# A change to a kernel

A Trainium2 kernel in raw Bass. Each change is traced through the code before it is run; then its result is given, and at the end why.

## The inputs

From the reference program:

~~~python
kernel_name = 'mk_vit_tower_d1_tok_img768_r4_37714f'
~~~

The reference program's inputs, by name, type and shape:

~~~text
x: float32 [64, 3, 112, 112]
L0_tok_ln1_g: float32 [3840]
L0_tok_ln1_b: float32 [3840]
L0_tok_w1: float32 [3840, 192]
L0_tok_b1: float32 [192]
L0_tok_ln2_g: float32 [960]
L0_tok_ln2_b: float32 [960]
L0_tok_w2: float32 [960, 192]
L0_tok_b2: float32 [192]
L0_attn_ln_g: float32 [192]
L0_attn_ln_b: float32 [192]
L0_attn_qw: float32 [192, 192]
L0_attn_qb: float32 [192]
L0_attn_kw: float32 [192, 192]
L0_attn_kb: float32 [192]
L0_attn_vw: float32 [192, 192]
L0_attn_vb: float32 [192]
L0_attn_inw: float32 [576, 192]
L0_attn_inb: float32 [576]
L0_attn_mow: float32 [192, 192]
L0_attn_mob: float32 [192]
L0_attn_ow: float32 [192, 192]
L0_attn_ob: float32 [192]
L0_ffn_norm1_w: float32 [192]
L0_ffn_norm1_b: float32 [192]
L0_ffn_qkv_w: float32 [576, 192]
L0_ffn_qkv_b: float32 [576]
L0_ffn_proj_w: float32 [192, 192]
L0_ffn_proj_b: float32 [192]
L0_ffn_norm2_w: float32 [192]
L0_ffn_norm2_b: float32 [192]
L0_ffn_w_gate: float32 [192, 8]
L0_ffn_W1: float32 [8, 192, 768]
L0_ffn_b1: float32 [8, 768]
L0_ffn_W2: float32 [8, 768, 192]
L0_ffn_b2: float32 [8, 192]
~~~

## The kernel

This version passes the check below. Parts that the changes do not touch are left out, as marked.

~~~python
from contextlib import ExitStack
import concourse.bass as bass
from concourse import mybir
F32 = mybir.dt.float32
BF16 = mybir.dt.bfloat16
I32 = mybir.dt.int32
U32 = mybir.dt.uint32
ALU = mybir.AluOpType
ACT = mybir.ActivationFunctionType
X = mybir.AxisListType.X
P = 128
B = 64
G = 7
T = G * G
D = 192
H2 = D // 2
# ... lines 17 to 20 left out
KC = CELL * CELL * CH // P
PATCH = 5 * CELL * CELL * CH
WAVE = PATCH // 4
NA = 7 * B
NB = 6 * B
# ... lines 26 to 29 left out
FRONT = 3
AH = 12
AHD = D // AH
NP = B // 2
E = 8
HID = 768
HC = HID // P
# ... lines 37 to 42 stand in the diff
UNIT_AT = [(1, 2, 16), (2, 1, 16), (3, 0, 32)]
C_ID = 0
C_MK = C_ID + P
# ... lines 46 to 49 left out
C_EPS = C_NH + 2
C_EI = C_EPS + 2
C_VAL = C_EI + E
C_ER = C_VAL + 2
# ... lines 54 to 60 stand in the diff
            if not full and not 0 <= t - lag < n:
                return None
            return (t - lag, (u - lag) % unroll, k + (u - lag) // unroll)
        return item
    first = -(-(depth - 1) // unroll)
    last = n // unroll
    for t in range(first * unroll):
        slot(at(t, t // unroll, t % unroll, False))
    with eng.Fori(first, last) as k:
        for u in range(unroll):
            slot(at(unroll * k + u, k, u, True))
    for t in range(last * unroll, n + depth - 1):
        slot(at(t, t // unroll, t % unroll, False))
class Windows:
    def __init__(self, nc, ctx, sb, sem, A, const, ones, xnT, wqkv, colg, mowT, owT, hall, base_d, h2_d, pe1, pt1, pp, s):
        self.nc, self.const, self.xnT, self.wqkv, self.colg, self.mowT, self.owT = nc, const, xnT, wqkv, colg, mowT, owT
        self.hall, self.base_d, self.h2_d, self.pe1, self.pt1, self.pp, self.s = hall, base_d, h2_d, pe1, pt1, pp, s
        own = ExitStack()
        self.stg = sb("stg", [H2 + 1, 2, 2, 3, P], to=own)
        self.qkv = sb("qkv", [P, 2, 3, 3 * D], to=own)
        self.prod = sb("prod", [P, 3, 3, D], to=own)
        self.sc = sb("sc", [P, 3, 3, WH], to=own)
        self.ex = sb("ex", [P, 3, 3, WH], to=own)
        self.mx = sb("mx", [P, 3, WH], to=own)
        self.ob = sb("ob", [P, 3, D], to=own)
        self.oT = sb("oT", [H2, 2, 3 * P], to=own)
        self.gall = sb("gall", [H2, 2, POS, B], to=own)
        self.g12 = sb("g12", [H2, 2, 15, B], to=own)
        self.accT = sb("accT", [H2, 2, 2 * TT, B], to=own)
        self.st3 = sb("st3", [H2 + 1, 2, 2, P], to=own)
        own.close()
        self.stg_set, self.stg_used, self.qkv_mm, self.qkv_out, self.qkv_free = sem("stg_set"), sem("stg_used"), sem("qkv_mm"), sem("qkv_out"), sem("qkv_free")
        self.w_sc, self.w_ex, self.w_o, self.o_T, self.o_out = sem("w_sc"), sem("w_ex"), sem("w_o"), sem("o_T"), sem("o_out")
        self.so_mm, self.so_out, self.pooled, self.gelu_set, self.acc_set = sem("so_mm"), sem("so_out"), sem("pooled"), sem("gelu_set"), sem("acc_set")
        self.st3_set, self.st3_used, self.mix_mm, self.h2_set = sem("st3_set"), sem("st3_used"), sem("mix_mm"), sem("h2_set")
    def gpsimd(self, pool):
# ... lines 97 to 99 left out
        def slot(item):
            if (it := item(0)):
                i, u, _ = it
                pool.wait_ge(self.stg_used, i + 1)
                for h in range(2):
                    src = xnT[:, h, bass.ds(FRONT + 6 * i, 6), :].rearrange("p (w s) b -> p s w b", s=3)
# ... lines 106 to 108 left out
        def mix(item):
            i, u, _ = item(0)
# ... lines 111 to 114 left out
    def tensor(self, pe):
        nc, mm = self.nc, self.nc.tensor.matmul
        pe1, pt1, pp, stg = self.pe1, self.pt1, self.pp, self.stg
        ident = self.const[:, C_ID:C_ID + P]
# ... lines 119 to 129 left out
        def slot(item):
            a, c = item(0), item(2)
            if c:
                i, u, _ = c
# ... lines 134 to 139 left out
            if a:
                i, u, _ = a
                pe.wait_ge(self.stg_set, i + 1)
                qkv(i, u, 0)
            if c:
                i, u, _ = c
# ... lines 146 to 151 left out
            if a:
                i, u, _ = a
# ... lines 154 to 157 left out
        def mix(item):
            i, u, _ = item(0)
# ... lines 160 to 165 left out
    def scalar(self, act):
        nc = self.nc
        pe1, pt1, pp, gall, colg = self.pe1, self.pt1, self.pp, self.gall, self.colg
# ... lines 169 to 174 left out
        def slot(item):
            a, b, c = item(0), item(1), item(2)
            if c:
                i, u, _ = c
# ... lines 179 to 182 left out
            if c:
                i, u, _ = c
                act.wait_ge(self.so_mm, i + 1)
                for m in range(2):
                    dst = gall[:, m, bass.ds(6 * i, 6), :].rearrange("p (w s) b -> p s w b", s=3)
# ... lines 188 to 192 left out
            if b:
                i, u, _ = b
# ... lines 195 to 202 left out
    def vector(self, dve):
        nc, v, xnT, qkv, prod = self.nc, self.nc.vector, self.xnT, self.qkv, self.prod
        dve.wait_ge(self.s["xh_out"], 25)
        for src, dst, n in ((FRONT, FRONT + 48, 15), (FRONT + 48, FRONT + 63, 3)):
# ... lines 207 to 219 left out
        def slot(item):
            if not (it := item(1)):
                return
            i, u, _ = it
# ... lines 224 to 228 left out
            sc, ex, mx = self.sc, self.ex, self.mx
# ... lines 230 to 266 left out
        def mix(item):
            i, u, _ = item(0)
            dve.wait_ge(self.mix_mm, i + 1)
            row = self.hall[:, bass.ds(i, 1), :].rearrange("p o d -> p (o d)")
            v.tensor_tensor(row, row, self.pp[:, u, 0:D], ALU.add).then_inc(self.h2_set, 1)
        run_slots(dve, TT, 1, mix)
    def sync(self, sp, bs_st, last):
        for n in range(4):
            sp.wait_ge(bs_st[n], 112)
        sp.dma_start(self.hall[:, 0:TT], self.base_d.rearrange("(i t) b d -> (t b) i d", t=2)).then_inc(self.s["base_ld"], 16)
        for g in range(5):
            sp.wait_ge(self.h2_set, 5 * g + 5)
            for q in range(2):
                dst = self.h2_d.rearrange("b (i t) d -> t b i d", t=2)[q, :, 5 * g:5 * g + 5, :]
# ... lines 281 to 296 stand in the diff
        self.st = sb("st", [P, 32], to=own)
        self.bn = sb("bn", [P, 2, 6], to=own)
        self.xh2 = sb("xh2", [P, D], to=own)
# ... lines 300 to 302 left out
        self.vbd = sb("vbd", [P, 2, 6, 2 * (AHD + 1)], to=own)
        self.pm = sb("pm", [P, AH, B], to=own)
        self.mx2 = sb("mx2", [P, AH], to=own)
# ... lines 306 to 313 stand in the diff
        self.i8 = sb("i8", [P, E], U32, to=own)
        self.idx = sb("idx", [P, 2], to=own)
# ... lines 316 to 363 stand in the diff
                g.tensor_tensor(st[:, 2:3], st[:, 1:2], eps, ALU.add)
                pool.drain()
                g.tensor_tensor(st[:, 2:3], st[:, 2:3], mhalf, ALU.pow)
# ... lines 367 to 373 left out
                g.tensor_tensor(st[:, 3:4], st[:, 3:4], mhalf, ALU.pow).then_inc(self.a_r, 1)
            if c:
                i = c[0]
                pool.wait_ge(self.c_var, i + 1)
                g.tensor_tensor(st[:, 8:9], st[:, 7:8], eps, ALU.add)
                pool.drain()
                g.tensor_tensor(st[:, 8:9], st[:, 8:9], mhalf, ALU.pow).then_inc(self.c_r, 1)
# ... lines 381 to 410 stand in the diff
        dve.wait_ge(self.s["h2_st"], 160)
        dve.drain()
        v.memset(self.pm[:], 0.0)
        v.memset(self.vbd[:], 0.0)
        dve.drain()
        v.memset(self.vbd[0:T, :, :, AHD:AHD + 1], 1.0)
        v.memset(self.vbd[B:B + T, :, :, 2 * AHD + 1:2 * AHD + 2], 1.0)
        v.memset(self.acc[:], 0.0)
        v.memset(self.xT2[H2:H2 + 1, 1], 1.0)
# ... lines 420 to 429 stand in the diff
            return t[:, bass.ds(i, 1), :].rearrange("p o d -> p (o d)")
        def stats(src, k, bnk):
            v.bn_stats(self.bn[:, bnk], src)
# ... lines 433 to 451 stand in the diff
                    for h in range(2):
                        k = pp[0:H2, 1, h * P + m * B:h * P + m * B + T].unsqueeze(1).to_broadcast([H2, 6, T])
                        last = v.tensor_tensor(self.kbd[:, m, h], k, const[0:H2, C_KM:C_KM + 6].unsqueeze(2).to_broadcast([H2, 6, T]), ALU.mult)
                last.then_inc(self.a_k, 1)
# ... lines 456 to 504 stand in the diff
                dve.drain()
                v.tensor_tensor(t[:, 1:3], self.oh[:], t[:, 0:1].to_broadcast([P, 2, E]), ALU.mult)
# ... lines 507 to 525 stand in the diff
        dve.drain()
        v.tensor_scalar(cnt256, cnt, 1 / ROWS, None, ALU.mult)
        dve.drain()
# ... lines 529 to 538 left out
        dve.drain()
        v.tensor_tensor(ge, js.unsqueeze(2).to_broadcast([P, NT, E]), cum.unsqueeze(1).to_broadcast([P, NT, E]), ALU.is_ge)
        dve.drain()
# ... lines 542 to 613 stand in the diff
                    last = f(self.xT2[0:H2, h], pt1[0:H2, 0, h * P:(h + 1) * P], ACT.Identity, bias=colg[:, h, 4:5], scale=colg[:, h, 3:4])
                last.then_inc(self.a_xT, 1)
            if n1 is not None:
                act.wait_ge(self.b_pv, n1)
                for m in range(2):
                    for e in range(2):
                        src = pp[m * B:m * B + T, 0, 256:256 + D].rearrange("p (h e d) -> p h e d", e=2, d=AHD)[:, :, e]
                        last = f(self.vbd[e * B:e * B + T, m, :, e * (AHD + 1):e * (AHD + 1) + AHD], src, ACT.Copy)
                last.then_inc(self.a_v, 1)
# ... lines 623 to 629 stand in the diff
            i, u, h = b
            act.wait_ge(self.e_T, i + 1)
            f(self.xsT[:].rearrange("p h n -> p (h n)"), pt1[0:H2, 0, :], ACT.Copy).then_inc(self.e_xT, 1)
        def hidden(item):
# ... lines 634 to 636 left out
            act.wait_ge(self.y_free, i + 1)
# ... lines 638 to 643 left out
            act.drain().then_inc(self.e_free, 1)
# ... lines 645 to 648 left out
    def tensor(self, pe):
        nc, mm, T_, pe1, pt1, pp = self.nc, self.nc.tensor.matmul, self.nc.tensor.transpose, self.pe1, self.pt1, self.pp
        ident, const = self.const[:, C_ID:C_ID + P], self.const
# ... lines 652 to 658 stand in the diff
                pe.wait_ge(self.b_on, n2)
                for m in range(2):
                    for h in range(2):
# ... lines 662 to 673 stand in the diff
                pe.wait_ge(self.a_k, n1)
                for g in range(2):
                    for m in range(2):
                        for h in range(2):
                            rows = H2 + h
                            mm(pp[0:H2, g, m * P:(m + 1) * P], self.wqk[0:rows, h, g * D + m * H2:g * D + (m + 1) * H2],
                               self.xT2[0:rows, h], start=(h == 0), stop=(h == 1))
# ... lines 681 to 686 stand in the diff
                    last = T_(pe1[:, n // 4, (n % 4) * P:(n % 4 + 1) * P], self.pm[:, 2 * n:2 * n + 2].rearrange("p h k -> p (h k)"), ident)
                last.then_inc(self.b_pT, 1)
            if n3 is not None:
                pe.wait_ge(self.c_out, n3 + 1)
                mm(pe1[:, 2, 256:256 + D], self.onT[0:H2, 0], self.wproj[0:H2, 0], start=True, stop=False)
                mm(pe1[:, 2, 256:256 + D], self.onT[:, 1], self.wproj[:, 1], start=False, stop=True).then_inc(self.c_proj, 1)
            if n5 is not None:
                pe.wait_ge(self.d_out, n5 + 1)
                for h in range(2):
                    last = mm(pe1[:, 3, 256:256 + E], self.xnT2[:, h], self.wgate[:, h], start=(h == 0), stop=(h == 1))
                last.then_inc(self.d_lg, 1)
            if n2 is not None:
                pe.wait_ge(self.b_pTo, n2 + 1)
                pe.wait_ge(self.a_v, n2 + 1)
# ... lines 701 to 705 left out
            if n0 is not None:
                pe.wait_ge(self.a_x, n0 + 1)
                pe.wait_ge(self.a_xT, n0)
# ... lines 709 to 717 stand in the diff
                pe.wait_ge(self.b_on, n2 + 1)
                pe.wait_ge(self.c_var, n2)
# ... lines 720 to 726 stand in the diff
        def expert(item):
            if (b := item(2)):
                i, u, h = b
                pe.wait_ge(self.e_xT, i + 1)
                for n in range(HC):
                    if n % 2 == 0:
                        pe.wait_ge(self.e_g, 3 * i + n // 2 + 1)
                    for m in range(2):
                        last = mm(pe1[:, n // 2, (n % 2) * ROWS:(n % 2 + 1) * ROWS], self.w1[:, u, m, n * P:(n + 1) * P], self.xsT[:, m], start=(m == 0), stop=(m == 1))
                    if n % 2:
                        last.then_inc(self.e_h, 1)
            if (a := item(1)):
                i, u, h = a
                pe.wait_ge(self.e_w[u], 48 * h + 48)
                pe.wait_ge(self.e_xT, i)
                for k in range(2):
                    for n in range(2):
                        last = T_(pt1[0:H2, 0, n * ROWS + k * P:n * ROWS + (k + 1) * P], self.xs[:, u, k, n * H2:(n + 1) * H2], ident)
                last.then_inc(self.e_T, 1)
            if (c := item(3)):
                i, u, h = c
                pe.wait_ge(self.e_g, 3 * i + 6)
                pe.wait_ge(self.e_w2[u], 32 * h + 32)
                pe.wait_ge(self.y_free, i + 1)
                for k in range(2):
                    for n in range(HC):
                        last = mm(pp[:, u, k * D:(k + 1) * D], self.hT[:, u, n, k * P:(k + 1) * P], self.w2[:, u, n], start=(n == 0), stop=(n == HC - 1))
                last.then_inc(self.e_y, 1)
        run_slots(pe, NT, 5, expert)
    def sync(self, sp):
        A, hall = self.A, self.hall
        sp.wait_ge(self.init, 2)
        for dst, src in ((self.wqk[0:H2], A["qkvT"]), (self.wqk[H2:H2 + 1, 1], A["qkvb"]), (self.wproj[0:H2], A["projT"]),
                         (self.wproj[H2:H2 + 1, 1], A["projb"]), (self.wgate[:], A["wgate"]), (self.n2[:, 0], A["n2"][0:1].to_broadcast([P, D])),
                         (self.n2[:, 1], A["n2"][1:2].to_broadcast([P, D]))):
            sp.dma_start(dst, src).then_inc(self.hw_ld, 16)
        for q in range(2):
            src = self.h2_d.rearrange("(i q) t d -> q t i d", q=2)[q, 0:T]
            for g in range(2):
                sp.dma_start(hall[q * B:q * B + T, 16 * g:16 * g + 16], src[:, 16 * g:16 * g + 16]).then_inc(self.h_ld, 16)
        sp.dma_start(self.xs_d[E * R:E * R + ROWS].rearrange("(k p) d -> p k d", k=2), self.zero[:]).then_inc(self.zero_st, 16)
        sp.wait_ge(self.meta_set, 1)
# ... lines 769 to 783 stand in the diff
            if b:
                i, u, h = b
                e = sp.value_load(self.meta[0:1, 0, bass.ds(i, 1)], min_val=0, max_val=E - 1)
# ... lines 787 to 802 stand in the diff
    with ctx:
        def sem(name):
            return ctx.enter_context(nc.semaphore(name))
        def ps(name, shape):
            return ctx.enter_context(nc.psum_tensor(name, shape, F32))
        def sb(name, shape, dt=F32, to=None):
            return (to or ctx).enter_context(nc.sbuf_tensor(name, shape, dt))
        def dram(name, shape, dt=F32):
# ... lines 811 to 818 stand in the diff
        xnT = sb("xnT", [H2, 2, FRONT + POS, B])
        wqkv = sb("wqkv", [H2 + 1, 2, 3 * D])
        colg = sb("colg", [H2, 2, 5])
# ... lines 822 to 854 left out
        pe1 = ps("pe1", [P, 4, 512])
        pt1 = ps("pt1", [P, 2, 512])
        pp = ps("pp", [P, 2, 512])
        c_ld, w_ld, w_ld2 = sem("c_ld"), sem("w_ld"), sem("w_ld2")
        ones_set = sem("ones_set")
        bias_mm, bias_out = sem("bias_mm"), sem("bias_out")
        wm_set, sum_mm, sum_out = sem("wm_set"), sem("sum_mm"), sem("sum_out")
        fold_mm, fold_out = sem("fold_mm"), sem("fold_out")
        x_ld = [sem("x_ld0"), sem("x_ld1"), sem("x_ld6")]
        raw_ld = sem("raw_ld")
        wave_set, wsq_set, sq_half, sq_free, sqs_set = sem("wave_set"), sem("wsq_set"), sem("sq_half"), sem("sq_free"), sem("sqs_set")
        tok_mm, tok_free = sem("tok_mm"), sem("tok_free")
        xh_set, xh_T, xh_out = sem("xh_set"), sem("xh_T"), sem("xh_out")
        bs_set = sem("bs_set")
        var_set, var_r = sem("var_set"), sem("var_r")
        hvar_set, hvar_r = sem("hvar_set"), sem("hvar_r")
        bs_st = [sem(f"bs_st{n}") for n in range(4)]
        NTOK = 25
# ... lines 873 to 879 stand in the diff
                return "last", 6, 14 * r + 6, 7
            i, j = (0, pos) if pos < 3 else (1, pos - 4)
# ... lines 882 to 888 left out
        def _(sp):
            sp.dma_start(const[:], A["consts"]).then_inc(c_ld, 16)
            for dst, src in ((gb[:], A["gb"]), (trow[:], A["tok_b"]), (w2[:], A["w2"])):
                sp.dma_start(dst, src).then_inc(w_ld, 16)
            for s in range(5):
                sp.dma_start(w1[:, s], A["w1"][:, s]).then_inc(w_ld, 16)
            for dst, src in ((inw[:], A["inw"]), (qkw[:], A["qkw"]), (inb[H2:H2 + 1, :], A["inb"]),
                             (colg[:], A["cols"]), (mowT[:], A["mowT"]), (owT[0:H2], A["owT"]), (owT[H2:H2 + 1, 1, :], A["ob"])):
                sp.dma_start(dst, src).then_inc(w_ld2, 16)
            def load_x(i, b):
                if b < 2:
                    sp.dma_start(xm[:, b].rearrange("p a c n -> p a (c n)"), A["xm"][bass.ds(i, 2)].rearrange("a p f -> p a f")).then_inc(x_ld[b], 16)
                else:
                    sp.dma_start(x6[:].rearrange("p a c n -> p (a c n)"), A["x6"][bass.ds(i, 1)].rearrange("a p f -> p (a f)")).then_inc(x_ld[2], 16)
# ... lines 903 to 937 left out
        def _(act):
            def squares(u, b, loads, a):
                act.wait_ge(x_ld[b], loads)
                act.wait_ge(sq_free, 2 * u + a + 1)
                src = xm[:, b, a].rearrange("p c n -> p (c n)") if b < 2 else x6[:, 2 * a:2 * a + 2].rearrange("p q c n -> p (q c n)")
# ... lines 943 to 946 left out
            def store(n, pos, r):
                _, _, t0, dt = tile_of(r, pos)
# ... lines 949 to 956 left out
            def put_T(n, pos, r):
                _, _, t0, dt = tile_of(r - 1, 6) if pos == 0 else tile_of(r, pos - 1)
                act.wait_ge(xh_T, n + 1)
                for h in range(2):
                    src = pt1[0:H2, pos % 2, h * P:(h + 1) * P].rearrange("p (t b) -> p t b", t=2)
                    for q in range(1 if dt == 1 else 2):
                        dst = xnT[:, h, bass.ds(FRONT + t0 + q * dt, 3 - dt if dt == 1 else 1), :]
# ... lines 964 to 990 left out
        def _(pool):
            nc.gpsimd.memset(ones[:], 1.0).then_inc(ones_set, 1)
            nc.gpsimd.memset(xh[:, 2], 0.0).then_inc(ones_set, 1)
            def add_squares(u, b, a):
                pool.wait_ge(sq_half, 2 * u + a + 1)
                if b < 2:
                    dst = sqs[:, b, a]
                    src = [sqt[:, c * NA:(c + 1) * NA] for c in range(KC)]
# ... lines 999 to 1234 left out
def lay_out(inputs):
# ... lines 1236 to 1330 left out
    c[:, C_VAL] = real
    c[:, C_VAL + 1] = np.where(real, 0, FAR)
    c[:, C_ER:C_ER + E] = np.arange(E) * R
# ... lines 1334 to 1339 stand in the diff
    import numpy as np
    import concourse.bacc as bacc
# ... lines 1342 to 1349 left out
~~~

## The check

Each version is built for the chip and then run in the instruction-level simulator with its race detector on. The run must end, and the outputs must be finite and agree with the reference within bounds. A version can fail by a data race, a semaphore race, a deadlock, NaN or inf, wrong values, a read of memory that it has not written, or a refusal by the build. The simulator fills memory that was never written with NaN and refuses most reads of bytes that still belong to an earlier tile. The race detector takes semaphore waits and drains, with what follows from them, as order. Queue order serves between TensorE's matmuls and transposes, except in the row-tile case below; on another engine it does not order a compute instruction's write after an earlier compute instruction's read, whatever the distance. It also counts as data races, when nothing orders them, two engines on one PSUM bank and 32-partition quadrant, reads included; two matmuls from different row tiles of one tiling mode into one bank and quadrant; and two Pool instructions in which different Q7 cores both read or both write the same 16 partitions, the cores being counted from each operand's start partition. A wait on an engine's compute instruction covers its earlier compute instructions. Most reads of SBUF or PSUM bytes last written under another tensor's name are refused, padding included.

## Change 1, to the kernel above

~~~diff
--- before.py
+++ after.py
@@ -37,6 +37,7 @@
 ROWS = 256
 NT = (2 * B * T + E * (ROWS - 1)) // ROWS
 R = B * T + ROWS
+DX = D + 1
 NROW = E * R + ROWS
 FAR = 1 << 20
 TT = (T + 1) // 2
@@ -54,7 +55,8 @@
 C_J = C_ER + E
 C_L8 = C_J + NT
 C_TRI = C_L8 + E * E
-NCONST = C_TRI + P
+C_ROW = C_TRI + P
+NCONST = C_ROW + 2 * NP
 def run_slots(eng, n, depth, slot, unroll=2):
     def at(t, k, u, full):
         def item(lag):
@@ -281,16 +283,16 @@
                 sp.dma_start(dst, self.hall[q * B:(q + 1) * B, 5 * g:5 * g + 5]).then_inc(self.s["h2_st"], 16)
         sp.wait_ge(self.s["h2_st"], 160)
 class Heads:
-    def __init__(self, nc, ctx, sb, sem, A, const, ones, colg, hall, h2_d, xs_d, ys_d, out, pe1, pt1, pp, s):
+    def __init__(self, nc, ctx, sb, sem, A, const, ones, colg, hall, h2_d, xs_d, yy_d, out, pe1, pt1, pp, s):
         self.nc, self.A, self.const, self.ones, self.colg, self.hall = nc, A, const, ones, colg, hall
-        self.h2_d, self.xs_d, self.ys_d, self.out = h2_d, xs_d, ys_d, out
+        self.h2_d, self.xs_d, self.yy_d, self.out = h2_d, xs_d, yy_d, out
         self.pe1, self.pt1, self.pp, self.s = pe1, pt1, pp, s
         self.wqk = sb("wqk", [H2 + 1, 2, 3 * D])
         self.wproj = sb("wproj", [H2 + 1, 2, D])
         self.wgate = sb("wgate", [H2, 2, E])
         self.n2 = sb("n2", [P, 2, D])
         self.gates = sb("gates", [P, NP, 2])
-        self.dest = sb("dest", [P, NP, 2], I32)
+        self.egs = sb("egs", [P, NP])
         self.meta = sb("meta", [1, 3, NT], I32)
         own = ExitStack()
         self.x2 = sb("x2", [P, NP, D], to=own)
@@ -306,8 +308,8 @@
         self.pT = sb("pT", [P, 6, P], to=own)
         self.on = sb("on", [P, D], to=own)
         self.onT = sb("onT", [H2 + 1, 2, P], to=own)
-        self.xn = sb("xn", [P, D], to=own)
-        self.xsrc = sb("xsrc", [P, D], to=own)
+        self.xn = sb("xn", [P, 2, D], to=own)
+        self.xsrc = sb("xsrc", [P, 2, 2, DX], to=own)
         self.xnT2 = sb("xnT2", [H2, 2, P], to=own)
         self.lg = sb("lg", [P, E], to=own)
         self.m8 = sb("m8", [P, E], to=own)
@@ -316,48 +318,47 @@
         self.oh = sb("oh", [P, 2, E], to=own)
         self.ohs = sb("ohs", [P, E], to=own)
         self.acc = sb("acc", [P, E], to=own)
-        self.eg = sb("eg", [P, 1], to=own)
         self.t8 = sb("t8", [P, 3, E], to=own)
         self.df = sb("df", [P, 2], to=own)
-        self.dst = sb("dst", [P, 2], I32, to=own)
-        self.zero = sb("zero", [P, 2, D], to=own)
+        self.dst = sb("dst", [P, 2, 2], I32, to=own)
+        self.zero = sb("zero", [P, 2, DX], to=own)
         self.mf = sb("mf", [P, 6, NT * E], to=own)
-        self.nf = sb("nf", [P, 5, E], to=own)
-        self.idxs = sb("idxs", [P, NP, 2], to=own)
-        self.offs = sb("offs", [P, NP * 2, E], to=own)
+        self.nf = sb("nf", [P, 4, E], to=own)
         own.close()
+        self.xdum = sb("xdum", [P, 2])
+        self.yl = sb("yl", [P, 4, 4, 2, D])
         ex = ExitStack()
         self.w1 = sb("ew1", [H2, 2, 2, HID], to=ex)
         self.b1 = sb("eb1", [P, 2, HC], to=ex)
         self.w2 = sb("ew2", [P, 2, HC, D], to=ex)
         self.b2 = sb("eb2", [P, 2, D], to=ex)
-        self.xs = sb("xs", [P, 2, 2, D], to=ex)
+        self.xs = sb("xs", [P, 2, 2, DX], to=ex)
+        self.yix = sb("yix", [P, 2, 2], I32, to=ex)
         self.xsT = sb("xsT", [H2, 2, ROWS], to=ex)
         self.hT = sb("hT", [P, 2, HC, ROWS], to=ex)
         self.ys = sb("ys", [P, 2, 2, D], to=ex)
         ex.close()
-        self.yg = sb("yg", [P, 4, 2, D], to=ctx)
-        self.di = sb("di", [P, 4, 2], I32)
         self.a_var, self.a_r, self.a_x, self.a_T, self.a_xT = sem("a_var"), sem("a_r"), sem("a_x"), sem("a_T"), sem("a_xT")
         self.a_qkv, self.a_q, self.a_v, self.a_k, self.b_s, self.b_sub = sem("a_qkv"), sem("a_q"), sem("a_v"), sem("a_k"), sem("b_s"), sem("b_sub")
         self.b_ex, self.b_pT, self.b_pTo, self.b_pv, self.b_on = sem("b_ex"), sem("b_pT"), sem("b_pTo"), sem("b_pv"), sem("b_on")
         self.c_T, self.c_out, self.c_proj, self.c_var, self.c_r = sem("c_T"), sem("c_out"), sem("c_proj"), sem("c_var"), sem("c_r")
         self.c_xn, self.c_nT, self.d_out, self.d_lg, self.d_oh = sem("c_xn"), sem("c_nT"), sem("d_out"), sem("d_lg"), sem("d_oh")
-        self.d_rank, self.d_eg, self.d_dst, self.scat, self.d_src = sem("d_rank"), sem("d_eg"), sem("d_dst"), sem("scat"), sem("d_src")
+        self.d_rank, self.d_eg, self.d_dst, self.d_src = sem("d_rank"), sem("d_eg"), sem("d_dst"), sem("d_src")
         self.h_ld, self.hw_ld, self.init, self.tot, self.meta_set = sem("h_ld"), sem("hw_ld"), sem("init"), sem("tot"), sem("meta_set")
         self.zero_st, self.e_T, self.e_xT, self.e_h, self.e_g = sem("zero_st"), sem("e_T"), sem("e_xT"), sem("e_h"), sem("e_g")
-        self.e_y, self.e_out, self.e_free, self.y_free, self.g_free = sem("e_y"), sem("e_out"), sem("e_free"), sem("y_free"), sem("g_free")
-        self.o_st, self.res_set = sem("o_st"), sem("res_set")
+        self.e_y, self.e_out, self.e_free, self.y_free, self.yl_set = sem("e_y"), sem("e_out"), sem("e_free"), sem("y_free"), sem("yl_set")
+        self.o_st, self.res_set, self.d_lgo, self.xs_used, self.o_set = sem("o_st"), sem("res_set"), sem("d_lgo"), sem("xs_used"), sem("o_set")
+        self.scat = [sem("scat0"), sem("scat1")]
         self.e_w = [sem("e_w0"), sem("e_w1")]
         self.e_w2 = [sem("e_w20"), sem("e_w21")]
         self.e_st = [sem("e_st0"), sem("e_st1")]
-        self.gat = [sem(f"gat{n}") for n in range(4)]
+        self.y_ld = [sem(f"y_ld{n}") for n in range(4)]
     def gpsimd(self, pool):
         nc, st, g = self.nc, self.st, self.nc.gpsimd
         pool.wait_ge(self.init, 2)
         eps, mhalf = self.const[:, C_EPS:C_EPS + 1], self.const[:, C_NH:C_NH + 1]
         def slot(item):
-            a, c, d = item(0), item(3), item(5)
+            a, c, d = item(0), item(3), item(6)
             if a:
                 i = a[0]
                 pool.wait_ge(self.a_var, i + 1)
@@ -381,30 +382,35 @@
                 rows = [t[:, bass.ds(i, 1), :].rearrange("p o d -> p (o d)") for t in (self.hall, self.x2)]
                 g.tensor_tensor(rows[0], rows[0], rows[1], ALU.add).then_inc(self.res_set, 1)
             if d:
-                i = d[0]
-                pool.wait_ge(self.d_src, i + 1)
+                i, u, _ = d
+                pool.wait_ge(self.d_src, i + 2)
                 pool.wait_ge(self.d_dst, i + 1)
-                at = self.dest[:, bass.ds(i, 1), :].rearrange("p o k -> p (o k)")
-                g.tensor_copy(self.dst[:], at)
+                g.tensor_copy(self.xsrc[:, u, :, D:DX], self.const[:, C_ROW:C_ROW + 2 * NP].rearrange("p (i k) -> p i k", k=2)[:, bass.ds(i, 1), :].rearrange("p o k -> p k o"))
                 pool.drain()
                 for k in range(2):
-                    g.indirect_dma_start(self.xs_d[:, :], bass.IndirectOffsetOnAxis(ap=self.dst[:, k:k + 1], axis=0),
-                                         self.xsrc[:], None, bounds_check=E * R - 1, oob_is_err=False).then_inc(self.scat, 16)
-        run_slots(pool, NP, 6, slot, unroll=1)
-        pool.wait_ge(self.meta_set, 1)
-        pool.wait_ge(self.e_st[0], NT // 2 * 16)
-        pool.wait_ge(self.e_st[1], NT // 2 * 16)
-        def gather(item):
-            i, u, _ = item(0)
-            pool.wait_ge(self.g_free, i + 1)
-            at = self.dest[:, bass.ds(i, 1), :].rearrange("p o k -> p (o k)")
-            g.tensor_copy(self.di[:, u], at)
+                    g.indirect_dma_start(self.xs_d[:, :], bass.IndirectOffsetOnAxis(ap=self.dst[:, u, k:k + 1], axis=0),
+                                         self.xsrc[:, u, k], None, bounds_check=E * R - 1, oob_is_err=False).then_inc(self.scat[u], 16)
+        run_slots(pool, NP, 7, slot)
+        held = self.xdum[:, 0:1], self.xdum[:, 1:2]
+        def expert(item):
             pool.drain()
-            for k in range(2):
-                g.indirect_dma_start(self.yg[:, u, k], None, self.ys_d[:, :],
-                                     bass.IndirectOffsetOnAxis(ap=self.di[:, u, k:k + 1], axis=0),
-                                     bounds_check=NT * ROWS - 1, oob_is_err=False).then_inc(self.gat[u], 16)
-        run_slots(pool, NP, 1, gather, unroll=4)
+            if (a := item(4)):
+                i, u, _ = a
+                pool.wait_ge(self.e_out, i + 1)
+                g.tensor_tensor(held[0], held[1], held[1], ALU.add)
+                pool.drain()
+                for k in range(2):
+                    g.indirect_dma_start(self.yy_d[:, :], bass.IndirectOffsetOnAxis(ap=self.yix[:, u, k:k + 1], axis=0),
+                                         self.ys[:, u, k], None, bounds_check=2 * NP * P - 1, oob_is_err=False).then_inc(self.e_st[u], 16)
+            if (b := item(2)):
+                i, u, h = b
+                pool.wait_ge(self.e_w[u], 48 * h + 48)
+                pool.wait_ge(self.e_st[u], 32 * h)
+                pool.drain()
+                g.tensor_tensor(held[0], held[1], held[1], ALU.add)
+                g.tensor_copy(self.yix[:, u], self.xs[:, u, :, D:DX].rearrange("p k o -> p (k o)")).then_inc(self.xs_used, 1)
+        pool.wait_ge(self.yl_set, 1)
+        run_slots(pool, NT, 5, expert)
     def vector(self, dve):
         nc, v, st, const, hall, x2 = self.nc, self.nc.vector, self.st, self.const, self.hall, self.x2
         pe1, pp = self.pe1, self.pp
@@ -420,10 +426,14 @@
         v.memset(self.onT[H2:H2 + 1, 1], 1.0)
         v.memset(self.zero[:], 0.0)
         v.memset(hall[:], 0.0)
+        dve.drain()
+        v.memset(self.zero[:, :, D:DX], float(FAR))
         dve.drain().then_inc(self.init, 2)
         dve.drain().then_inc(self.e_free, 2)
         dve.drain().then_inc(self.y_free, 2)
         dve.drain().then_inc(self.e_g, 3)
+        dve.drain().then_inc(self.xs_used, 2)
+        dve.drain().then_inc(self.d_src, 1)
         dve.wait_ge(self.h_ld, 64)
         dve.wait_ge(self.hw_ld, 16 * 7)
         def row(t, i):
@@ -433,19 +443,52 @@
             dve.drain()
             v.bn_aggr(st[:, k:k + 2], self.bn[:, bnk])
         def slot(item):
-            n0, n1, n2, n3, n4, n5 = (item(lag) and item(lag)[0] for lag in range(6))
-            dve.drain()
+            n0, n1, n2, n3, n4, n6 = (item(lag) and item(lag)[0] for lag in (0, 1, 2, 3, 4, 6))
+            if n4 is not None:
+                xn = self.xn[:, item(4)[1]]
+            lg = self.lg
+            dve.drain()
+            if n6 is not None:
+                dve.wait_ge(self.d_lg, n6 + 1)
+                v.tensor_copy(lg[:], pe1[:, 3, 256:256 + E]).then_inc(self.d_lgo, 1)
+            if n4 is not None:
+                dve.wait_ge(self.c_r, n4 + 1)
+                dve.wait_ge(self.d_src, n4)
+                v.tensor_scalar(xn, row(x2, n4), st[:, 6:7], st[:, 8:9], ALU.subtract, ALU.mult)
+            dve.drain()
+            if n6 is not None:
+                v.max(self.m8[:], lg[:])
+            if n4 is not None:
+                v.tensor_tensor(xn, xn, self.n2[:, 0], ALU.mult)
+            dve.drain()
+            if n6 is not None:
+                v.max_index(self.i8[:], self.m8[:], lg[:])
+                dve.wait_ge(self.d_eg, n6)
+                v.tensor_tensor(st[:, 12:13], self.m8[:, 1:2], self.m8[:, 0:1], ALU.subtract)
+            if n4 is not None:
+                v.tensor_tensor(xn, xn, self.n2[:, 1], ALU.add).then_inc(self.c_xn, 1)
+            if n0 is not None:
+                v.bn_stats(self.bn[:, 0], row(hall, n0))
+            dve.drain()
+            if n6 is not None:
+                v.tensor_copy(self.idx[:], self.i8[:, 0:2])
+            if n0 is not None:
+                v.bn_aggr(st[:, 0:2], self.bn[:, 0]).then_inc(self.a_var, 1)
             if n2 is not None:
                 dve.wait_ge(self.b_s, n2 + 1)
                 sc = pe1[:, 0:2, 0:6 * T].rearrange("p n (h k) -> p n h k", h=6)
                 v.tensor_reduce(self.mx2[:].rearrange("p (n h) -> p n h", n=2), sc, X, ALU.max)
-                dve.drain()
+            dve.drain()
+            if n2 is not None:
                 v.tensor_tensor(self.pm[:].rearrange("p (n h) k -> p n h k", n=2)[:, :, :, 0:T], sc,
                                 self.mx2[:].rearrange("p (n h) -> p n h", n=2).unsqueeze(3).to_broadcast([P, 2, 6, T]),
                                 ALU.subtract).then_inc(self.b_sub, 1)
-            if n0 is not None:
-                stats(row(hall, n0), 0, 0)
-                dve.drain().then_inc(self.a_var, 1)
+            if n6 is not None:
+                for k in range(2):
+                    v.tensor_scalar(self.oh[:, k], const[:, C_EI:C_EI + E], self.idx[:, k:k + 1], const[:, C_VAL:C_VAL + 1],
+                                    ALU.is_equal, ALU.mult)
+                dve.drain()
+                v.tensor_tensor(self.ohs[:], self.oh[:, 0], self.oh[:, 1], ALU.add).then_inc(self.d_oh, 1)
             if n1 is not None:
                 dve.wait_ge(self.a_qkv, n1 + 1)
                 for m in range(2):
@@ -456,49 +499,26 @@
             if n0 is not None:
                 dve.wait_ge(self.a_r, n0 + 1)
                 v.tensor_scalar(row(x2, n0), row(hall, n0), st[:, 0:1], st[:, 2:3], ALU.subtract, ALU.mult)
-                dve.drain()
+            dve.drain()
+            if n0 is not None:
                 v.tensor_scalar(self.xh2[:], row(x2, n0), st[:, 3:4], None, ALU.mult).then_inc(self.a_x, 1)
-            if n4 is not None:
-                dve.wait_ge(self.c_r, n4 + 1)
-                dve.wait_ge(self.c_nT, n4)
-                dve.wait_ge(self.d_src, n4)
-                v.tensor_scalar(self.xn[:], row(x2, n4), st[:, 6:7], st[:, 8:9], ALU.subtract, ALU.mult)
-                dve.drain()
-                v.tensor_tensor(self.xn[:], self.xn[:], self.n2[:, 0], ALU.mult)
-                dve.drain()
-                v.tensor_tensor(self.xn[:], self.xn[:], self.n2[:, 1], ALU.add).then_inc(self.c_xn, 1)
             if n3 is not None:
                 dve.wait_ge(self.c_proj, n3 + 1)
                 v.tensor_tensor(row(x2, n3), row(x2, n3), pe1[:, 2, 256:256 + D], ALU.add)
                 dve.drain()
-                stats(row(x2, n3), 6, 1)
-                dve.drain().then_inc(self.c_var, 1)
-            if n5 is not None:
-                dve.wait_ge(self.d_lg, n5 + 1)
-                v.tensor_copy(self.lg[:], pe1[:, 3, 256:256 + E])
-                dve.drain()
-                v.max(self.m8[:], self.lg[:])
-                dve.drain()
-                v.max_index(self.i8[:], self.m8[:], self.lg[:])
-                v.tensor_tensor(st[:, 12:13], self.m8[:, 1:2], self.m8[:, 0:1], ALU.subtract)
-                dve.drain()
-                v.tensor_copy(self.idx[:], self.i8[:, 0:2])
-                v.tensor_copy(row(self.idxs, n5), self.i8[:, 0:2])
-                dve.drain()
-                for k in range(2):
-                    v.tensor_scalar(self.oh[:, k], const[:, C_EI:C_EI + E], self.idx[:, k:k + 1], const[:, C_VAL:C_VAL + 1],
-                                    ALU.is_equal, ALU.mult)
-                dve.drain()
-                v.tensor_tensor(self.ohs[:], self.oh[:, 0], self.oh[:, 1], ALU.add).then_inc(self.d_oh, 1)
+                v.bn_stats(self.bn[:, 1], row(x2, n3))
+            o = pe1[:, 1, 0:AH * (AHD + 1)].rearrange("p (h d) -> p h d", h=AH)
             if n2 is not None:
                 dve.wait_ge(self.b_pv, n2 + 1)
-                o = pe1[:, 1, 0:AH * (AHD + 1)].rearrange("p (h d) -> p h d", h=AH)
                 v.reciprocal(self.mx2[:], o[:, :, AHD:AHD + 1].rearrange("p h o -> p (h o)"))
-                dve.drain()
+            dve.drain()
+            if n2 is not None:
                 v.tensor_tensor(self.on[:].rearrange("p (h d) -> p h d", h=AH), o[:, :, 0:AHD],
                                 self.mx2[:].unsqueeze(2).to_broadcast([P, AH, AHD]), ALU.mult).then_inc(self.b_on, 1)
-            if n5 is not None:
-                dve.wait_ge(self.d_rank, n5 + 1)
+            if n3 is not None:
+                v.bn_aggr(st[:, 6:8], self.bn[:, 1]).then_inc(self.c_var, 1)
+            if n6 is not None:
+                dve.wait_ge(self.d_rank, n6 + 1)
                 t = self.t8
                 v.tensor_tensor(t[:, 0], self.pt1[:, 1, 0:E], const[:, C_ER:C_ER + E], ALU.add)
                 v.tensor_tensor(self.acc[:], self.acc[:], self.ohs[:], ALU.add)
@@ -507,19 +527,12 @@
                 dve.drain()
                 v.tensor_reduce(self.df[:], t[:, 1:3], X, ALU.add)
                 dve.drain()
-                v.tensor_scalar(row(self.dest, n5), self.df[:], const[:, C_VAL + 1:C_VAL + 2], None, ALU.add).then_inc(self.d_dst, 1)
-                dve.wait_ge(self.d_eg, n5 + 1)
-                v.tensor_scalar(st[:, 13:14], self.eg[:], 1.0, None, ALU.add)
-                dve.drain()
-                g1, g2 = (self.gates[:, bass.ds(n5, 1), k:k + 1].rearrange("p o k -> p (o k)") for k in range(2))
-                v.reciprocal(g1, st[:, 13:14])
-                dve.drain()
-                v.tensor_tensor(g2, g1, self.eg[:], ALU.mult)
-        run_slots(dve, NP, 6, slot, unroll=1)
+                v.tensor_scalar(self.dst[:, item(6)[1]], self.df[:], const[:, C_VAL + 1:C_VAL + 2], None, ALU.add).then_inc(self.d_dst, 1)
+        run_slots(dve, NP, 7, slot)
         dve.drain().then_inc(self.tot, 1)
         dve.wait_ge(self.tot, 2)
         nf, mf = self.nf, self.mf
-        cnt, cnt256, nt, cum, off = (nf[:, n] for n in range(5))
+        cnt, cnt256, nt, cum = (nf[:, n] for n in range(4))
         ge = mf[:, 0].rearrange("p (j e) -> p j e", e=E)
         js, ers = const[:, C_J:C_J + NT], const[:, C_ER:C_ER + E]
         v.tensor_copy(cnt, pe1[:, 3, 0:E])
@@ -542,72 +555,76 @@
         te, tl = mf[:, 3, 0:NT], mf[:, 4, 0:NT]
         v.tensor_reduce(te, ge, X, ALU.add)
         v.tensor_tensor(mf[:, 5].rearrange("p (j e) -> p j e", e=E), ge, nt.unsqueeze(1).to_broadcast([P, NT, E]), ALU.mult)
-        v.tensor_tensor(off, cum, nt, ALU.subtract)
         dve.drain()
         v.tensor_reduce(tl, mf[:, 5].rearrange("p (j e) -> p j e", e=E), X, ALU.add)
-        v.scalar_tensor_tensor(off, off, float(ROWS), ers, ALU.mult, ALU.subtract)
-        v.tensor_tensor(self.offs[:], self.idxs[:].rearrange("p i k -> p (i k)").unsqueeze(2).to_broadcast([P, 2 * NP, E]),
-                        const[:, C_EI:C_EI + E].unsqueeze(1).to_broadcast([P, 2 * NP, E]), ALU.is_equal)
         dve.drain()
         v.tensor_tensor(tl, js, tl, ALU.subtract)
-        v.tensor_tensor(self.offs[:], self.offs[:], off.unsqueeze(1).to_broadcast([P, 2 * NP, E]), ALU.mult)
         dve.drain()
         v.tensor_scalar(tl, tl, float(ROWS), None, ALU.mult)
-        v.tensor_reduce(self.idxs[:].rearrange("p i k -> p (i k)"), self.offs[:], X, ALU.add)
         dve.drain()
         v.scalar_tensor_tensor(tl, te, float(R), tl, ALU.mult, ALU.add)
         dve.drain()
         v.tensor_scalar(self.meta[:, 0], te[0:1], float(E - 1), None, ALU.min)
         v.tensor_scalar(self.meta[:, 1], tl[0:1], float(E * R), None, ALU.min)
         v.tensor_tensor(self.meta[:, 2, 0:E], cnt[0:1], ers[0:1], ALU.add)
-        dve.wait_ge(self.scat, 32 * NP)
-        v.tensor_tensor(self.dest[:], self.dest[:], self.idxs[:], ALU.add)
         dve.drain().then_inc(self.meta_set, 1)
+        dve.wait_ge(self.d_eg, NP)
+        g1, g2 = self.gates[:, :, 0], self.gates[:, :, 1]
+        v.tensor_scalar(g1, self.egs[:], 1.0, None, ALU.add)
+        dve.drain()
+        v.reciprocal(g1, g1)
+        dve.drain()
+        v.tensor_tensor(g2, g1, self.egs[:], ALU.mult)
+        for n in range(2):
+            dve.wait_ge(self.scat[n], 16 * NP)
+        v.memset(self.xdum[:], 0.0)
+        v.memset(self.yl[:], 0.0).then_inc(self.yl_set, 1)
         def expert(item):
             if not (c := item(3)):
                 return
             i, u, h = c
             dve.wait_ge(self.e_y, i + 1)
             dve.wait_ge(self.e_w2[u], 32 * h + 32)
-            dve.wait_ge(self.e_st[u], 16 * h)
+            dve.wait_ge(self.e_st[u], 32 * h)
             v.tensor_tensor(self.ys[:, u], pp[:, u, 0:2 * D].rearrange("p (k d) -> p k d", k=2),
                             self.b2[:, u:u + 1, :].to_broadcast([P, 2, D]), ALU.add).then_inc(self.e_out, 1)
             dve.drain().then_inc(self.y_free, 1)
         run_slots(dve, NT, 5, expert)
         dve.wait_ge(self.res_set, NP)
-        v.memset(self.yg[:], 0.0).then_inc(self.g_free, 4)
-        def combine(item):
-            i, u, h = item(0)
-            dve.wait_ge(self.gat[u], 32 * h + 32)
+        for n in range(NP // 4):
+            dve.wait_ge(self.y_ld[n % 4], 32 * (n // 4) + 32)
             for k in range(2):
-                v.scalar_tensor_tensor(row(hall, i), self.yg[:, u, k], self.gates[:, bass.ds(i, 1), k:k + 1].rearrange("p o k -> p (o k)"),
-                                       row(hall, i), ALU.mult, ALU.add)
-                dve.drain()
-            dve.drain().then_inc(self.g_free, 1)
-        run_slots(dve, NP, 1, combine, unroll=4)
+                for i in range(4):
+                    m = 4 * n + i
+                    v.scalar_tensor_tensor(hall[:, m], self.yl[:, n % 4, i, k], self.gates[:, m, k:k + 1], hall[:, m], ALU.mult, ALU.add)
+                dve.drain()
+            dve.drain().then_inc(self.o_set, 1)
     def scalar(self, act):
         nc, f, pe1, pt1, pp, colg = self.nc, self.nc.scalar.activation, self.pe1, self.pt1, self.pp, self.colg
         act.wait_ge(self.init, 2)
         def slot(item):
-            n0, n1, n2, n5 = (item(lag) and item(lag)[0] for lag in (0, 1, 2, 5))
-            if n5 is not None:
-                act.wait_ge(self.c_nT, n5 + 1)
-                f(self.xnT2[:], pe1[0:H2, 3, 0:2 * P].rearrange("p (h n) -> p h n", h=2), ACT.Copy).then_inc(self.d_out, 1)
+            n0, n1, n2, n5, n6 = (item(lag) and item(lag)[0] for lag in (0, 1, 2, 5, 6))
             if n2 is not None:
                 act.wait_ge(self.b_sub, n2 + 1)
                 f(self.pm[:, :, 0:T], self.pm[:, :, 0:T], ACT.Exp, scale=AHD ** -0.5).then_inc(self.b_ex, 1)
             if n1 is not None:
                 act.wait_ge(self.a_qkv, n1 + 1)
                 f(self.qT[:], pp[0:H2, 0, 0:2 * P].rearrange("p (h n) -> p h n", h=2), ACT.Copy).then_inc(self.a_q, 1)
+            if n5 is not None:
+                u = item(5)[1]
+                act.wait_ge(self.c_xn, n5 + 1)
+                act.wait_ge(self.scat[u], 32 * item(5)[2])
+                f(self.xsrc[:, u, :, 0:D], self.xn[:, u:u + 1].to_broadcast([P, 2, D]), ACT.Copy).then_inc(self.d_src, 1)
+            if n5 is not None:
+                act.wait_ge(self.c_nT, n5 + 1)
+                f(self.xnT2[:], pe1[0:H2, 3, 0:2 * P].rearrange("p (h n) -> p h n", h=2), ACT.Copy).then_inc(self.d_out, 1)
             if n2 is not None:
                 act.wait_ge(self.b_pT, n2 + 1)
                 f(self.pT[:, 0:4].rearrange("p h n -> p (h n)"), pe1[:, 0], ACT.Copy)
                 f(self.pT[:, 4:6].rearrange("p h n -> p (h n)"), pe1[:, 1, 0:2 * P], ACT.Copy).then_inc(self.b_pTo, 1)
-            if n5 is not None:
-                act.wait_ge(self.scat, 32 * n5)
-                f(self.xsrc[:], self.xn[:], ACT.Copy).then_inc(self.d_src, 1)
-                act.wait_ge(self.d_oh, n5 + 1)
-                f(self.eg[:], self.st[:, 12:13], ACT.Exp).then_inc(self.d_eg, 1)
+            if n6 is not None:
+                act.wait_ge(self.d_oh, n6 + 1)
+                f(self.egs[:, bass.ds(n6, 1)], self.st[:, 12:13], ACT.Exp).then_inc(self.d_eg, 1)
             if n0 is not None:
                 act.wait_ge(self.a_T, n0 + 1)
                 for h in range(2):
@@ -623,7 +640,7 @@
             if n2 is not None:
                 act.wait_ge(self.c_T, n2 + 1)
                 f(self.onT[0:H2], pe1[0:H2, 2, 0:2 * P].rearrange("p (h n) -> p h n", h=2), ACT.Copy).then_inc(self.c_out, 1)
-        run_slots(act, NP, 6, slot, unroll=1)
+        run_slots(act, NP, 7, slot)
         def expert(item):
             if not (b := item(1)):
                 return
@@ -652,7 +669,7 @@
         pe.wait_ge(self.init, 2)
         pe.wait_ge(self.hw_ld, 16 * 7)
         def slot(item):
-            n0, n1, n2, n3, n5 = (item(lag) and item(lag)[0] for lag in (0, 1, 2, 3, 5))
+            n0, n1, n2, n3, n5, n6 = (item(lag) and item(lag)[0] for lag in (0, 1, 2, 3, 5, 6))
             if n2 is not None:
                 pe.wait_ge(self.a_q, n2 + 1)
                 pe.wait_ge(self.a_k, n2 + 1)
@@ -662,12 +679,6 @@
                         last = mm(pe1[m * B:(m + 1) * B, h, 0:6 * T], self.qT[:, h, m * B:(m + 1) * B],
                                   self.kbd[:, m, h].rearrange("p h k -> p (h k)"), start=True, stop=True)
                 last.then_inc(self.b_s, 1)
-            if n5 is not None:
-                pe.wait_ge(self.c_xn, n5 + 1)
-                pe.wait_ge(self.d_oh, n5)
-                for h in range(2):
-                    last = T_(pe1[0:H2, 3, h * P:(h + 1) * P], self.xn[:, h * H2:(h + 1) * H2], ident)
-                last.then_inc(self.c_nT, 1)
             if n1 is not None:
                 pe.wait_ge(self.a_xT, n1 + 1)
                 pe.wait_ge(self.a_v, n1)
@@ -681,6 +692,12 @@
                 for h in range(2):
                     last = mm(pp[:, 0, 256:256 + D], self.xT2[0:H2 + h, h], self.wqk[0:H2 + h, h, 2 * D:3 * D], start=(h == 0), stop=(h == 1))
                 last.then_inc(self.a_qkv, 1)
+            if n5 is not None:
+                pe.wait_ge(self.c_xn, n5 + 1)
+                pe.wait_ge(self.d_lgo, n5)
+                for h in range(2):
+                    last = T_(pe1[0:H2, 3, h * P:(h + 1) * P], self.xn[:, item(5)[1], h * H2:(h + 1) * H2], ident)
+                last.then_inc(self.c_nT, 1)
             if n2 is not None:
                 pe.wait_ge(self.b_ex, n2 + 1)
                 for n in range(6):
@@ -709,9 +726,9 @@
                 for h in range(2):
                     last = T_(pt1[0:H2, 0, h * P:(h + 1) * P], self.xh2[:, h * H2:(h + 1) * H2], ident)
                 last.then_inc(self.a_T, 1)
-            if n5 is not None:
-                pe.wait_ge(self.d_oh, n5 + 1)
-                pe.wait_ge(self.d_dst, n5)
+            if n6 is not None:
+                pe.wait_ge(self.d_oh, n6 + 1)
+                pe.wait_ge(self.d_dst, n6)
                 mm(pt1[:, 1, 0:E], self.ones[:], self.acc[:], start=True, stop=False)
                 mm(pt1[:, 1, 0:E], const[:, C_TRI:C_TRI + P], self.ohs[:], start=False, stop=True).then_inc(self.d_rank, 1)
             if n2 is not None:
@@ -720,7 +737,7 @@
                 for h in range(2):
                     last = T_(pe1[0:H2, 2, h * P:(h + 1) * P], self.on[:, h * H2:(h + 1) * H2], ident)
                 last.then_inc(self.c_T, 1)
-        run_slots(pe, NP, 6, slot, unroll=1)
+        run_slots(pe, NP, 7, slot)
         pe.wait_ge(self.tot, 1)
         mm(pe1[:, 3, 0:E], self.ones[:], self.acc[:], start=True, stop=True).then_inc(self.tot, 1)
         pe.wait_ge(self.meta_set, 1)
@@ -769,15 +786,18 @@
         for e in range(E):
             at = sp.value_load(self.meta[0:1, 2, e:e + 1], min_val=0, max_val=E * R - ROWS)
             sp.dma_start(self.xs_d[bass.ds(at, ROWS)].rearrange("(k p) d -> p k d", k=2), self.zero[:]).then_inc(self.zero_st, 16)
-        sp.wait_ge(self.scat, 32 * NP)
+        for n in range(2):
+            sp.wait_ge(self.scat[n], 16 * NP)
         sp.wait_ge(self.zero_st, 16 * (E + 1))
+        sp.wait_ge(self.d_eg, NP)
         def slot(item):
-            a, b, c = item(0), item(1), item(4)
+            a, b = item(0), item(1)
             if a:
                 i, u, h = a
                 e = sp.value_load(self.meta[0:1, 0, bass.ds(i, 1)], min_val=0, max_val=E - 1)
                 at = sp.value_load(self.meta[0:1, 1, bass.ds(i, 1)], min_val=0, max_val=E * R)
                 sp.wait_ge(self.e_free, i + 1)
+                sp.wait_ge(self.xs_used, i + 1)
                 sp.dma_start(self.w1[:, u], A["W1"][bass.ds(e, 1)].rearrange("e p h f -> p (e h) f")).then_inc(self.e_w[u], 16)
                 sp.dma_start(self.b1[:, u], A["b1"][bass.ds(e, 1)].rearrange("e p c -> p (e c)")).then_inc(self.e_w[u], 16)
                 sp.dma_start(self.xs[:, u], self.xs_d[bass.ds(at, ROWS)].rearrange("(k p) d -> p k d", k=2)).then_inc(self.e_w[u], 16)
@@ -787,16 +807,23 @@
                 sp.wait_ge(self.y_free, i + 1)
                 sp.dma_start(self.w2[:, u], A["W2"][bass.ds(e, 1)].rearrange("e p c d -> p (e c) d")).then_inc(self.e_w2[u], 16)
                 sp.dma_start(self.b2[:, u], A["b2"][bass.ds(e, 1)].to_broadcast([P, D])).then_inc(self.e_w2[u], 16)
-            if c:
-                i, u, h = c
-                sp.wait_ge(self.e_out, i + 1)
-                sp.dma_start(self.ys_d[bass.ds(i * ROWS, ROWS)].rearrange("(k p) d -> p k d", k=2), self.ys[:, u]).then_inc(self.e_st[u], 16)
-        run_slots(sp, NT, 5, slot)
-        for g in range(8):
-            sp.wait_ge(self.g_free, 4 * g + 8)
+        run_slots(sp, NT, 2, slot)
+        sp.wait_ge(self.yl_set, 1)
+        for n in range(2):
+            sp.wait_ge(self.e_st[n], NT // 2 * 32)
+        def load(n):
             for q in range(2):
-                dst = self.out.rearrange("(i q) t d -> q t i d", q=2)[q, :, 4 * g:4 * g + 4]
-                sp.dma_start(dst, hall[q * B:q * B + T, 4 * g:4 * g + 4]).then_inc(self.o_st, 16)
+                src = self.yy_d.rearrange("(i q t k) d -> q t i k d", q=2, t=B, k=2)[q, 0:T, 4 * n:4 * n + 4]
+                sp.dma_start(self.yl[q * B:q * B + T, n % 4], src).then_inc(self.y_ld[n % 4], 16)
+        for n in range(4):
+            load(n)
+        for n in range(NP // 4):
+            sp.wait_ge(self.o_set, n + 1)
+            for q in range(2):
+                dst = self.out.rearrange("(i q) t d -> q t i d", q=2)[q, :, 4 * n:4 * n + 4]
+                sp.dma_start(dst, hall[q * B:q * B + T, 4 * n:4 * n + 4]).then_inc(self.o_st, 16)
+            if n + 4 < NP // 4:
+                load(n + 4)
         sp.wait_ge(self.o_st, 256)
 def build(nc, A, out, stop=99):
     ctx = ExitStack()
@@ -811,8 +838,8 @@
             return nc.dram_tensor(name, shape, dt, kind="Internal").ap()
         base_d = dram("base_d", [2 * TT, B, D])
         h2_d = dram("h2_d", [B, 2 * TT, D])
-        xs_d = dram("xs_d", [NROW, D])
-        ys_d = dram("ys_d", [NT * ROWS, D])
+        xs_d = dram("xs_d", [NROW, DX])
+        yy_d = dram("yy_d", [NP * P * 2, D])
         const = sb("const", [P, NCONST])
         ones = sb("ones", [P, P])
         ident = const[:, C_ID:C_ID + P]
@@ -873,7 +900,7 @@
         s = {"xh_out": xh_out, "tok_free": tok_free, "base_ld": sem("base_ld"), "h2_st": sem("h2_st")}
         hall = sb("hall", [P, NP, D])
         wins = Windows(nc, ctx, sb, sem, A, const, ones, xnT, wqkv, colg, mowT, owT, hall, base_d, h2_d, pe1, pt1, pp, s) if stop >= 2 else None
-        heads = Heads(nc, ctx, sb, sem, A, const, ones, colg, hall, h2_d, xs_d, ys_d, out, pe1, pt1, pp, s) if stop >= 4 else None
+        heads = Heads(nc, ctx, sb, sem, A, const, ones, colg, hall, h2_d, xs_d, yy_d, out, pe1, pt1, pp, s) if stop >= 4 else None
         block = ctx.enter_context(nc.Block())
         def tile_of(r, pos):
             if pos == 3:
@@ -1334,6 +1361,7 @@
     c[:, C_J:C_J + NT] = np.arange(NT)
     c[:, C_L8:C_L8 + E * E] = (np.arange(E)[:, None] >= np.arange(E)[None]).reshape(-1)
     c[:, C_TRI:C_TRI + P] = p[:, None] < p[None]
+    c[:, C_ROW:] = (2 * (P * np.arange(NP)[None, :, None] + p[:, None, None]) + np.arange(2)).reshape(P, -1)
     g["consts"] = c
     return g
 def kernel(**inputs):
~~~

### Trace

1. Hunks.
- Constants: `DX` = 193; `C_ROW` adds 64 columns of row numbers.
- Heads tensors: `dest`, `idxs`, `offs`, `eg`, `yg`, `di` go. New or resized: `egs`, `xn` [P,2,D], `xsrc` [P,2,2,DX], `dst` [P,2,2], `zero` and `xs` with DX, `nf` [P,4,E], `xdum`, `yl` [P,4,4,2,D], `yix`. New semaphores: `scat[2]`, `y_ld[4]`, `d_lgo`, `xs_used`, `yl_set`, `o_set`.
- Pool: scatter at lag 6 with a row-number column; the gather is replaced by a scatter of `ys` into `yy_d`.
- DVE: slot reordered, depth 7, unroll 2; gates after the loop; combine from `yl`.
- ACT: `xsrc` copy at lag 5, `egs` at lag 6.
- PE: `xn` transpose moved, waits `d_lgo`; rank at lag 6.
- SP: new waits, `yl` loads; DRAM shapes; `lay_out`.

2. Numbers. NT = (6272+2040)//256 = 32, NP = 32, R = 3392. Depth 7, unroll 2 gives first = 3 and last = 16. Slots 0..5 and 32..37 are static, and u = item mod 2.

3. `d_src` is preset to 1 and reaches j+2 after the ACT copy of item j.
- Pool `wait_ge(d_src, i + 2)` needs copy i.
- DVE rewrites `xn[:, u]` for item n4 after `wait_ge(d_src, n4)`, which needs copy n4-2, the last ACT reader of that half.
- The PE reader is the transpose of item n4-2. Copy n4-2 does not cover it, since that ACT slot waits on `c_nT` only afterwards. But with t = n4+4, n6 = n4-2, and DVE first runs `wait_ge(d_lg, n6 + 1)`, a later PE instruction than that transpose. For n4 = 0, 1 no earlier reader exists.

4. `xsrc[:, u, :, 0:D]`: ACT waits `scat[u] >= 32*(i//2)`. Item 2 needs 32 from item 0; item 31 needs 480. Pool's two DMAs of item i cannot start before copy i, so the count is exact. Pool's write of column D for item i follows `d_src >= i+2`, hence also that `scat` wait. The total per semaphore is 16·32 = 512 = `16 * NP`.

5. Can DVE overwrite `dst[:, u]` for item i while the scatter of item i-2 still reads its indices? DVE waits `d_rank >= i+1`. PE issued `d_lg` of item i in the previous slot after `d_out >= i+1`. ACT raised that after its `scat[u]` wait for item i-2, so the chain orders the write.

6. Bank `pe1[:, 3]`.
- The transpose of item i waits `d_lgo >= i` (DVE read of logits i-1). Logits i-1 waited `d_out >= i`, which covers ACT's earlier read.
- Logits i wait `d_out >= i+1`.
- DVE reads after `d_lg`. ACT's next read needs `c_nT`, which is behind `d_lgo`.
One engine at a time holds the bank.

7. `st[:, 12:13]`: DVE writes after `d_eg >= n6`, and ACT reads after `d_oh >= n6+1`. `lg`, `m8`, `i8`, `idx`, `oh` have drains between writer and reader. `ohs` of item i is written after DVE's previous-slot wait on `d_rank >= i`. `acc` is rewritten after `d_rank`, and PE waits `d_dst >= n6`.

8. Statistics. `bn_aggr(st[:, 6:8])` for n3 comes at the end of slot t, after the top-of-slot read for n4 = n3-1, with drains between. Pool's write of `st[:, 8:9]` follows `c_var`. `bn_aggr(st[:, 0:2])` follows the previous slot's read across the top drain. The pool row add for lag 3 has its waits in omitted lines 367 to 373 and unprinted context; not judged. In `mx2`, the subtract reads and the reciprocal writes, with the now unconditional drain between.

9. Deadlock within slot t?
- DVE top needs `d_lg` (PE, t-1), `c_r` (pool, t-1), `d_src` and `d_eg` (ACT, earlier slots).
- `b_s` from PE needs `a_q`, `a_k`, `b_on` of t-1.
- PE's transpose needs `c_xn` (t-1) and `d_lgo` (DVE top).
- ACT's `scat` wait for item t-5 needs the scatter of item t-7, issued by pool in slot t-1 after `d_dst` at the end of DVE t-1.
- ACT's `a_qkv` precedes PE's transpose, and `c_nT` precedes `b_pT`, in both engines' order.
No cycle appears.

10. Aliasing. `xdum`, `yl` and most of the `ex` tensors land on bytes freed by `own.close()`.
- Sizes per partition: `x2` alone is 24576 B, `xdum` 8 B, `yl` 4·4·2·192·4 = 24576 B. So `xdum` and `yl` cover `x2` and at most the start of `st`, if allocation resumes there.
- The `yl` memset waits only on `scat`. Pool's last read of `x2` (`res_set`, item 31, slot 34) precedes the drained scatters of items 29..31, so `scat` = 512 covers it. The old `res_set` wait before the memset is replaced by this chain.
- SP writes `w1`, `xs` after `meta_set`, `scat`, `zero_st`, `d_eg >= NP`. DVE's gates code after `meta_set` touches only the persistent `gates` and `egs`.
- Does the `yl` tail touch `st`? ACT's read is covered by `d_eg >= NP`. The memset follows drains.
- `yl` reaching `zero`, which SP DMAs are still reading, would need far more bytes than these sizes give.
- The SBUF total cannot be formed; `yl` adds about 18 KiB over `yg`.

11. Expert loop on pool.
- `yix[:, u]` for item i is written after `e_w[u] >= 48h+48` and `e_st[u] >= 32h`. In slot t the scatter of item t-4, same u, is issued first, so the wait can be met.
- The scatter of item i reads `yix` written two slots earlier, with drains between.
- `xs_used` is preset to 2; SP `>= i+1` needs the copy of item i-2. SP slot t needs pool slot t's copy. That needs `e_out` of t-4 and its `w2`, loaded in SP slot t-3. No cycle.
- DVE rewrites `ys[:, u]` after `e_st[u] >= 32h`, which is exact. The total is 16·32 = 512.
- `xdum` and `yl` memsets precede `yl_set`; a wait on an engine's compute instruction covers its earlier compute instructions.
- The two dummy adds write `held[0]` with drains between; the following copy touches other tensors, each core on its own partitions.

12. Values. The row number 2(128i+p)+k, at most 8191, is exact in fp32. The load view `(i q t k)` gives 128i·2+2(64q+t)+k, which matches. Padding rows carry FAR = 2^20, beyond `bounds_check` 8191, and are skipped. A tile reads at most 256 rows from a multiple of 256 below cnt, inside the scattered rows plus the 256 zero rows. Spare tiles clamp to E·R, also FAR. Every real (i,p,k) with t < 49 is written once, and only `0:T` is loaded. Rows 49..63 of `yl` hold the memset zeros.

13. Final stage. `y_ld[n%4]` takes 32 per load; n = 4 waits 64. `load(n + 4)` follows `o_set >= n+1`, which frees that `yl` slot. The first loads follow `yl_set` and both `e_st` totals. `g1` in-place operations are drained. `o_st` = 8·2·16 = 256.

14. Semaphore presets: `xs_used` +2 and `d_src` +1 precede other increments through DVE's later `c_xn` and `yl_set`. SP waits on `xs_used` after `meta_set`.

15. Weighing. No printed line gives a certain fault. The riskiest new access is the `dst[:, u]` rewrite against an in-flight scatter, closed by `act.wait_ge(self.scat[u], 32 * item(5)[2])` through `d_out` and `d_rank`. Residual risk lies in SBUF space, register use under unroll 2, and alias overlap. The forecast is a pass.

Verdict before the run: it passes the check (chance of passing: 66 in 100).

### Result

The version passed the check.

## Why change 1 passed

A near version read memory that it had not written, or went out of bounds:

~~~text
RuntimeError: Attempt to read data for sbuf tensor xdum (id: 89) accessed memory that's potentially conflicting with
  - x2 (line 832, 
~~~

From that version to this one (the hunks that bear on the fault; 7 others are left out):

~~~diff
--- before.py
+++ after.py
@@ -406,6 +407,8 @@
                 pool.wait_ge(self.e_w[u], 48 * h + 48)
                 pool.wait_ge(self.e_st[u], 32 * h)
+                pool.drain()
                 g.tensor_tensor(held[0], held[1], held[1], ALU.add)
                 g.tensor_copy(self.yix[:, u], self.xs[:, u, :, D:DX].rearrange("p k o -> p (k o)")).then_inc(self.xs_used, 1)
+        pool.wait_ge(self.yl_set, 1)
         run_slots(pool, NT, 5, expert)
     def vector(self, dve):
@@ -423,5 +426,4 @@
         v.memset(self.onT[H2:H2 + 1, 1], 1.0)
         v.memset(self.zero[:], 0.0)
-        v.memset(self.xdum[:], 0.0)
         v.memset(hall[:], 0.0)
         dve.drain()
@@ -575,4 +578,5 @@
         for n in range(2):
             dve.wait_ge(self.scat[n], 16 * NP)
+        v.memset(self.xdum[:], 0.0)
         v.memset(self.yl[:], 0.0).then_inc(self.yl_set, 1)
         def expert(item):
~~~

The new operand `xdum` is the fragile place. It is allocated first after `own.close()`, and the message shows that it shares bytes with `x2`, the first `own` tensor. The rule comes from the check and the message: most reads of bytes last written under another tensor's name are refused.

In the near version `v.memset(self.xdum[:], 0.0)` stood among the initial memsets. The slot loop then wrote `row(x2, n0)` over those bytes. Pool's `g.tensor_tensor(held[0], held[1], held[1], ALU.add)`, likely the one for item 0 in expert slot 2, read bytes that belonged to `x2`.

Here the memset follows `dve.wait_ge(self.scat[n], 16 * NP)`, that is 512 on each semaphore. The last scatters come after a `pool.drain()` that follows Pool's last read of `x2`. `v.memset(self.yl[:], 0.0).then_inc(self.yl_set, 1)` covers the earlier memset, and `pool.wait_ge(self.yl_set, 1)` holds the first dummy add behind it. Pool's own `e_w` wait would not do so, because SP's loads do not wait on `yl_set`; a version with the late memset and without that wait is not run.

No printed line reads `held[0]`, so the stale value would likely not reach an output on a chip (not run). The simulator pass settles nothing about the chip.

The trace in hindsight. Steps 10 and 11 decided it: `xdum` lies on `x2`, and its memset precedes `yl_set`. Step 11 did not quote `pool.wait_ge(self.yl_set, 1)`, and step 15 ranked `dst[:, u]` above this place.

Step 10, "waits only on `scat`", is false: `dve.wait_ge(self.d_eg, NP)` also precedes the memset. Step 10, "adds about 18 KiB over `yg`", is the true difference of the two sizes (24576 B against 6144 B) but not the change of footprint: `yg` came after `ex.close()`, while `yl` is live beside the `ex` tensors, so they likely start 24576 B higher on its account.

Step 10 guessed the placement; the message confirms the overlap with `x2`. Step 8 left the lag-3 row add unjudged, and its reason, "has its waits in omitted lines 367 to 373 and unprinted context", is false: those lines belong to the `if a:` branch, while the `if c:` branch that holds the row add is printed in full and waits on `pool.wait_ge(self.c_var, i + 1)`. The pass settles space, registers and alias order for the check.

To carry over. When a change allocates a tensor after a scope is closed, check that its first write comes after the last access to the tensor whose bytes it takes over, and that a wait or an explicit drain orders its first reader behind that write, dummy operands included.
